# A change to a kernel

A Trainium2 kernel in raw Bass. Each change is traced through the code before it is run; then its result is given, and at the end why.

## The inputs

From the reference program:

~~~python
kernel_name = 'mk_seq_preln_d1_jaxref_r8_da3bb0'
~~~

The reference program's inputs, by name, type and shape:

~~~text
L0_attn_x: float32 [8, 512, 128]
L0_attn_Wq: float32 [128, 128]
L0_attn_bq: float32 [128]
L0_attn_Wk: float32 [128, 128]
L0_attn_bk: float32 [128]
L0_attn_Wv: float32 [128, 128]
L0_attn_bv: float32 [128]
L0_attn_Wo: float32 [128, 128]
L0_attn_bo: float32 [128]
L0_ffn_Wg_s: float32 [256, 128]
L0_ffn_Wu_s: float32 [256, 128]
L0_ffn_Wd_s: float32 [128, 256]
L0_ffn_Wg: float32 [8, 256, 128]
L0_ffn_Wu: float32 [8, 256, 128]
L0_ffn_Wd: float32 [8, 128, 256]
L0_ffn_Wr: float32 [8, 128]
L0_ffn_rb: float32 [8]
~~~

## The kernel

This version passes the check below. Parts that the changes do not touch are left out, as marked.

~~~python
from contextlib import ExitStack
import numpy as np
import concourse.bass as bass
from concourse import mybir
ALU = mybir.AluOpType
ACT = mybir.ActivationFunctionType
AX = mybir.AxisListType
F32 = mybir.dt.float32
F16 = mybir.dt.float16
U32 = mybir.dt.uint32
I32 = mybir.dt.int32
P = 128
ROWS, SEQ, DM = 8, 512, 128
HEADS, DK = 16, 8
GROUPS, PER = 4, 4
TT = SEQ // P
EXP, HID, CH = 9, 256, 2
ROUTED = EXP - 1
PAD = ROUTED + 6
# ... lines 20 to 24 left out
SIN_SCALE = -float(np.nextafter(np.float32(2.0 * np.pi / GRID), np.float32(0.0)))
# ... lines 26 to 33 left out
XSCALE, WSCALE = 256.0, 64.0
HSCALE = 16.0
UNSCALE = 1.0 / (XSCALE * WSCALE)
DOWN_UNSCALE = 1.0 / (HSCALE * WSCALE)
# ... lines 38 to 40 left out
SLOTS = 2 * GROUPS * TT
# ... lines 42 to 45 left out
TAIL = ROWS * SLOTS
# ... lines 47 to 51 left out
S_COPYO, S_OUT, S_RES, S_STATS2, S_AGGR2, S_POW2, S_APPLY2, S_XHI, S_XLO = 3, 6, 7, 8, 9, 9, 11, 14, 15
S_XT2, S_COPYX2, S_ROUTE, S_LOGIT, S_TANH, S_TOP, S_CHOOSE = 16, 17, 19, 20, 20, 21, 22
S_PREFIX, S_DISPATCH, S_SCATTER = 23, 24, 27
# ... lines 55 to 98 stand in the diff
            slots.append(a)
        a += 1
    return tiles, slots
TILES, GU_SLOT = plan()
NT = len(TILES)
# ... lines 104 to 109 left out
D_SLOT = down_slots()
HID_SLOT = GU_SLOT
ROUTED_TILES = [i for i, tile in enumerate(TILES) if tile[0] == SPARSE]
RANK = {i: r for r, i in enumerate(ROUTED_TILES)}
D_MAIN = sum(a < TAIL + 2 for a in D_SLOT)
GU_MAIN = sum(a < TAIL + 2 for a in GU_SLOT)
LAST_TILE = {}
for _i, _tile in enumerate(TILES):
    LAST_TILE[_tile[:2]] = _i
END = D_SLOT[-1] + 1
# ... lines 120 to 132 stand in the diff
Y_SLOT = [D_SLOT[i] + 1 for i in ROUTED_TILES]
LAST_RANK = [RANK[LAST_TILE[SPARSE, g]] for g in range(len(ROUTE_GROUPS))]
def gather_slots():
    taken = {scatter_slot(g, k) for g in range(len(ROUTE_GROUPS)) for k in range(SCATTERS[g])}
    out = []
    for g in range(len(ROUTE_GROUPS)):
        a, mine = Y_SLOT[LAST_RANK[g]] + 6, []
        while len(mine) < SCATTERS[g]:
            if a not in taken:
                mine.append(a)
                taken.add(a)
            a += 1
        out.append(mine)
    return out
GATHER_SLOT = gather_slots()
GATHERS_BEFORE = [sum(SCATTERS[:g]) for g in range(len(ROUTE_GROUPS))]
def combine_slot(g, row):
# ... lines 150 to 156 stand in the diff
LO_DVE = [i for i in HI_ACT if HID_SLOT[i] + 1 in _gathering or GATHER_SLOT[-1][-1] <= HID_SLOT[i] <= GATHER_SLOT[-1][-1] + 3]
HI_DVE = [i for i in range(NT) if i not in HI_ACT]
LO_POOL = [i for i in range(NT) if i not in LO_DVE]
LO_SLOT = [a + 1 if i in HI_ACT else a for i, a in enumerate(HID_SLOT)]
Y_ACT = [i for i in ROUTED_TILES if D_SLOT[i] >= TAIL + 2]
READ_DVE = [i for i in range(NT) if i not in Y_ACT]
def at(slots):
    found = {}
    for i, a in enumerate(slots):
        found.setdefault(a, []).append(i)
# ... lines 167 to 173 stand in the diff
def scatters_at(a):
    return [(g, k // (2 * TT), k // 2 % TT, k % 2) for g in range(len(ROUTE_GROUPS))
            for k in [a - scatter_slot(g, 0)] if 0 <= k < SCATTERS[g]]
def gathers_at(a):
    return [(g, k // (2 * TT), k // 2 % TT, k % 2) for g in range(len(ROUTE_GROUPS))
            for k, slot in enumerate(GATHER_SLOT[g]) if slot == a]
# ... lines 180 to 186 left out
def sine_attention_moe_kernel(nc, x, wq, bq, wk, bk, wv, bv, wo, bo, wgu, wd, wr, rb, ident, out):
    with ExitStack() as ctx:
        def sb(name, shape, dt=F32):
            return ctx.enter_context(nc.sbuf_tensor(name, shape, dt))
        def ps(name, shape):
            return ctx.enter_context(nc.psum_tensor(name, shape, F32))
        def sem(name):
            return ctx.enter_context(nc.semaphore(name))
        def sems(name, n):
            return [sem(f"{name}{i}") for i in range(n)]
        def dram(name, shape, dt):
            return nc.dram_tensor(name, shape, dt, kind="Internal").ap()
# ... lines 199 to 222 left out
        q_parts, k_parts, k_minus = (sb(n, [P, 2, SEQ], F16) for n in ("q_parts", "k_parts", "k_minus"))
        o_t = sb("o_t", [P, SEQ])
        x_pack = [sb(f"x_pack{i}", [P, TT, 2 * DM], F16) for i in range(4)]
        x2_t = [sb(f"x2_t{i}", [P, 2 * SEQ], F16) for i in range(TURNED)]
        first_q, first_k = (x2_t[i][:, :].rearrange("p (h t) -> p h t", h=2) for i in range(2))
        put_q_hi, put_q_lo, put_k_hi, put_k_lo = (
# ... lines 229 to 235 stand in the diff
        hid_lo = [sb(f"hid_lo{i}", [P, HID], F16) for i in range(HB)]
        y_sb = [sb(f"y_sb{i}", [P, DM]) for i in range(YR)]
        y_back = sb("y_back", [P, MAXN * 2 + SCATTERS[-1], DM])
        stage = [y_back[:, :, :].rearrange("p t n -> p (t n)")[:, i * WCOLS:(i + 1) * WCOLS] for i in range(2)]
        zeros = sb("zeros", [P, 2 * DM], F16)
        logit, tanh_z = sb("logit", [P, TT, ROUTED]), sb("tanh_z", [P, TT, ROUTED])
        prob, rest = sb("prob", [P, TT, PAD]), sb("rest", [P, TT, PAD])
        top8, wanted = sb("top8", [P, TT, 8]), sb("wanted", [P, TT, 8])
        mask = [sb(f"mask{i}", [P, MAXN + 1, ROUTED], F16) for i in range(2)]
        weight = [sb(f"weight{i}", [P, MAXN, ROUTED]) for i in range(2)]
        place = [[sb(f"place{i}{c}", [P, MAXN], U32) for c in "ab"] for i in range(len(ROUTE_GROUPS))]
        share = [[sb(f"share{i}{c}", [P, MAXN]) for c in "ab"] for i in range(len(ROUTE_GROUPS))]
        expert = [sb(f"expert{i}", [P, MAXT], I32) for i in range(len(ROUTE_GROUPS))]
        spread, whole = sb("spread", [P, ROUTED]), sb("whole", [P, ROUTED])
        scan = [sb(f"scan{i}", [P, 2 * ROUTED]) for i in range(4)]
        before = sb("before", [P, ROUTED])
        pos, chosen = sb("pos", [P, MAXN, ROUTED]), sb("chosen", [P, MAXN, ROUTED])
        far, both = sb("far", [P, MAXN]), sb("both", [P, MAXN])
        is_far, far_w, near_w = (sb(n, [P, MAXN, ROUTED]) for n in ("is_far", "far_w", "near_w"))
        tile_no, started, passed = sb("tile_no", [P, MAXT]), sb("started", [P, MAXT, ROUTED]), sb("passed", [P, MAXT])
# ... lines 256 to 263 stand in the diff
        magic_step, magic_rows, bias_ready = sem("magic_step"), sem("magic_rows"), sem("bias_ready")
        staged, w_hi_ready, w_split = sems("staged", 2), sem("w_hi_ready"), sem("w_split")
        stats_done, mv_done, var_ready, rstd_ready = (
            sems(n, 2) for n in ("stats_done", "mv_done", "var_ready", "rstd_ready"))
        xn_ready, xs_ready, x_hi_ready, pack_ready = (sem(n) for n in ("xn_ready", "xs_ready", "x_hi_ready", "pack_ready"))
        res_ready = sem("res_ready")
        xt1_done, xt_ready = sem("xt1_done"), sem("xt_ready")
        q_done, k_done, v_done = sem("q_done"), sem("k_done"), sem("v_done")
        qf_ready, kf_ready, v_ready = sem("qf_ready"), sem("kf_ready"), sem("v_ready")
        q_hi_ready, k_hi_ready = sem("q_hi_ready"), sem("k_hi_ready")
        q_split, k_split, k_negated = sem("q_split"), sem("k_split"), sem("k_negated")
        q_stored, k_stored = sem("q_stored"), sem("k_stored")
        puts_clear, puts_ready, put_done = sem("puts_clear"), sem("puts_ready"), sem("put_done")
        q_placed, k_placed, q_loaded, k_loaded = sem("q_placed"), sem("k_placed"), sem("q_loaded"), sem("k_loaded")
        scored, sined, summed = sem("scored"), sem("sined"), sem("summed")
        o_ready, y_done, x1_done = sem("o_ready"), sem("y_done"), sem("x1_done")
        xt2_done, x2t_ready = sem("xt2_done"), sem("x2t_ready")
        r_done, logit_ready, tanh_ready = sem("r_done"), sem("logit_ready"), sem("tanh_ready")
# ... lines 282 to 292 stand in the diff
            return x_all[:, (b * TT + t) * DM:(b * TT + t + 1) * DM]
        block = ctx.enter_context(nc.Block())
        def gu_bank(i):
            return g_banks[i % BANKS] if i >= GU_MAIN else g_ps[:, :]
        def d_bank(i):
            return (d_banks[i % BANKS] if i >= D_MAIN else d_ps[:, :])[:, 0:DM]
        def own(e):
            return ROUTED if e == 0 else e - 1
        def wait_hi(engine, i):
            if i in HI_ACT:
                engine.wait_ge(hi_by_act, HI_ACT.index(i) + 1)
            else:
                engine.wait_ge(hi_by_dve, HI_DVE.index(i) + 1)
        def wait_lo(engine, i):
            if i in LO_DVE:
                engine.wait_ge(lo_by_dve, LO_DVE.index(i) + 1)
            else:
                engine.wait_ge(lo_by_pool, LO_POOL.index(i) + 1)
        def wait_read(engine, i):
            if i in Y_ACT:
                engine.wait_ge(y_copied, Y_ACT.index(i) + 1)
            else:
                engine.wait_ge(d_read, READ_DVE.index(i) + 1)
        def back_rows(g, row):
            return 2 * MAXN if g == len(ROUTE_GROUPS) - 1 else row * 2 * TT
# ... lines 318 to 323 stand in the diff
            x_tiles = x.rearrange("b (t p) d -> p b t d", p=P)
            out_rows = out.rearrange("b (t p) d -> p b t d", p=P)
# ... lines 326 to 334 left out
            def store_q(n):
                sync.wait_ge(q_split, n + 1)
                hi, lo = (q_parts[:, i:i + 1, :] for i in range(2))
                sync.dma_start(q_four[:, 0:2], hi.broadcast_to([P, 2, SEQ])).then_inc(q_stored, 16)
                sync.dma_start(q_four[:, 2:4], lo.broadcast_to([P, 2, SEQ])).then_inc(q_stored, 16)
                sync.dma_start(q_three[:, 0:2], hi.broadcast_to([P, 2, SEQ])).then_inc(q_stored, 16)
                sync.dma_start(q_three[:, 2:3], lo).then_inc(q_stored, 16)
# ... lines 342 to 355 left out
            def stage_weights(e):
                if e >= 2:
                    sync.wait_ge(w_split, e - 1)
                mine = stage[e % 2]
# ... lines 360 to 389 stand in the diff
            sync.dma_start(bo_s[:, :], bo.partition_broadcast(P)).then_inc(ld_small, 16)
            sync.dma_start(rb_s[:, :], rb.partition_broadcast(P)).then_inc(ld_small, 16)
# ... lines 392 to 394 left out
            for a in range(END + 1):
                b, s = divmod(a, SLOTS)
                ahead = s - FIRST_SHIFT if b == 0 else s
                for r in ROWS_AT.get(a, ()):
                    load_rows(r)
                for r in Y_AT.get(a, ()):
                    store_y(r)
                if s == 2 and b + 2 < ROWS:
# ... lines 403 to 409 stand in the diff
                        store_q(b + 1)
                    if ahead == S_LOADQ:
# ... lines 412 to 416 left out
                e = prep_at(a - 2)
                if e is not None and e + 2 < EXP:
# ... lines 419 to 428 stand in the diff
                sync.wait_ge(y_stored[i], 16 * len(range(i, len(ROUTED_TILES), YR)))
        @block.tensor
        def _(pe):
# ... lines 432 to 445 left out
            def project_k(n, bank):
                if n:
                    pe.wait_ge(qf_ready, n + 1)
                if n >= 2:
                    pe.wait_ge(x1_done, n - 1)
# ... lines 451 to 458 left out
            def scores(b, u):
# ... lines 460 to 466 left out
                if b or u >= 2:
                    pe.wait_ge(sined, b * SLOTS + u - 1)
# ... lines 469 to 510 left out
            def route(j):
                pe.wait_ge(x2t_ready, j + 1)
                x_t = x2_t[j % TURNED]
                for t in range(TT):
                    here = r_ps[:, t * ROUTED:(t + 1) * ROUTED]
                    hi, lo = (x_t[:, half * SEQ + t * P:half * SEQ + (t + 1) * P] for half in range(2))
# ... lines 517 to 521 left out
            def ranks(g):
                last = ROUTE_GROUPS[g][-1]
                t0 = token_tile(g, ROUTE_GROUPS[g][0], 0)
                picked = mask[g % 2]
                pe.wait_ge(mask_ready, last + 1)
                pe.wait_ge(logit_ready, last + 1)
                pe.matmul(r_ps[:, t0 * ROUTED:(MAXN + 1) * ROUTED], upper[:, :],
                          picked[:, t0:MAXN + 1, :].rearrange("p t e -> p (t e)"), start=True, stop=False, skip_group_check=True)
                for t in range(t0, MAXN):
                    later = MAXN - t
                    mm = pe.matmul(r_ps[:, (t + 1) * ROUTED:(MAXN + 1) * ROUTED].rearrange("p (t e) -> p t e", e=ROUTED), ones[:, :],
                                   picked[:, t:t + 1, :].broadcast_to([P, later, ROUTED]),
                                   start=False, stop=(later == 1), skip_group_check=True)
                mm.then_inc(ranked, 1)
            place_of = {}
            def look_up(g, first, end):
                pe.wait_ge(experts_ready, g + 1)
                _, found = nc.values_load_multi_w_load_instructions(
                    expert[g][0:1, first:end], engines=[mybir.EngineType.PE], min_val=0, max_val=(ROUTED - 1) * P,
                    skip_runtime_bounds_check_because="tile_experts clamps the table")
# ... lines 542 to 557 stand in the diff
                pe.wait_ge(w_split, 1 if kind == SHARED else EXP)
                if i >= GU_MAIN + BANKS - 1:
                    pe.wait_ge(hid_ready, i - BANKS + 1)
                elif i:
                    pe.wait_ge(hid_ready, min(i, GU_MAIN))
                bank = gu_bank(i)
                for c in range(2 * CH):
                    here = bank[:, c * P:(c + 1) * P]
# ... lines 566 to 569 left out
                mm.then_inc(gu_done, 1)
            def down(i):
# ... lines 572 to 576 left out
                here = d_bank(i)
                for c in range(CH):
                    hi, lo = (half[i % HB][:, c * P:(c + 1) * P] for half in (hid_hi, hid_lo))
# ... lines 580 to 607 left out
            for a in range(END + 1):
                b, s = divmod(a, SLOTS)
                tail = a - TAIL
# ... lines 611 to 640 left out
                if 1 <= b < ROWS:
                    if s == S_OUT:
                        project_out(b - 1)
                    if s == S_XT2:
# ... lines 645 to 651 stand in the diff
                if tail == E_XT2:
# ... lines 653 to 658 stand in the diff
                act.wait_ge(xt1_done, n + 1)
                if n:
                    act.wait_ge(v_done, n)
                act.activation(xn_t[:, :], r_ps[:, :], ACT.Copy).then_inc(xt_ready, 1)
            def scale_q(n, bank):
# ... lines 664 to 666 left out
                act.activation(qf[:, :], bank, ACT.Identity, bias=bqs[:, 0:1], scale=float(QSCALE)).then_inc(qf_ready, 1)
            def scale_k(n, bank):
# ... lines 669 to 671 left out
                act.activation(kf[:, :], bank, ACT.Identity, bias=bks[:, 0:1], scale=KSCALE).then_inc(kf_ready, 1)
            def sine(b, u):
                k = u // 2
                act.wait_ge(scored, b * SLOTS + u + 1)
                if b or k >= RING:
                    act.wait_ge(summed, b * UNITS + k - RING + 1)
                act.activation(attn[k % RING][:, 2 * (u % 2):2 * (u % 2) + 2, :], score[u % 2][:, :, :], ACT.Sin,
                               scale=SIN_SCALE).then_inc(sined, 1)
# ... lines 680 to 684 left out
            def copy_x2(j):
                act.wait_ge(xt2_done, j + 1)
                act.activation(x2_t[j % TURNED][:, :], r_ps[:, :].bitcast(F16), ACT.Copy).then_inc(x2t_ready, 1)
            def tanh_half(j):
                act.wait_ge(logit_ready, j + 1)
                act.activation(tanh_z[:, :, :], logit[:, :, :], ACT.Tanh, scale=0.5).then_inc(tanh_ready, 1)
            def silu(i):
                act.wait_ge(gu_done, i + 1)
                if i >= 2:
                    act.wait_ge(hid_ready, i - 1)
                act.activation(gate[i % 2][:, :], gu_bank(i)[:, 0:HID], ACT.Silu, scale=UNSCALE).then_inc(gate_ready, 1)
            def hidden_hi(i):
                act.wait_ge(hid_ready, i + 1)
                act.wait_ge(down_done, i - HB + 1)
                act.activation(hid_hi[i % HB][:, :], hid[i % HR][:, :], ACT.Copy).then_inc(hi_by_act, 1)
            def copy_y(i):
                r = RANK[i]
                act.wait_ge(down_done, i + 1)
                if r >= YR:
                    act.wait_ge(y_stored[r % YR], 16 * (r // YR))
# ... lines 705 to 721 left out
            for a in range(END + 1):
                b, s = divmod(a, SLOTS)
                tail = a - TAIL
# ... lines 725 to 756 left out
        def _(dve):
# ... lines 758 to 812 left out
            def k_neg(n):
                dve.wait_ge(k_split, n + 1)
                dve.tensor_scalar(k_minus[:, :, :], k_parts[:, :, :], -1.0, None, ALU.mult).then_inc(k_negated, 1)
# ... lines 816 to 820 left out
            def place_keys(pair, bank):
                dve.wait_ge(put_done, 1 + pair if pair < 2 else 2 * pair + 1)
                dve.tensor_scalar(keys[0][:, pair, :], bank, k_rest[:, 0:1], None, ALU.add).then_inc(k_placed, 1)
            def place_queries(pair, bank):
                dve.wait_ge(put_done, 2 * pair + 2)
                dve.tensor_scalar(queries[0][:, pair, :], bank, q_rest[:, 0:1], None, ALU.add).then_inc(q_placed, 1)
# ... lines 827 to 837 left out
            def residual(j):
                dve.wait_ge(y_done, j + 1)
                dve.wait_ge(res_ready, j + 1)
                dve.tensor_tensor(x_row(j), r_ps[:, :], x_row(j), ALU.add).then_inc(x1_done, 1)
                dve.wait_ge(x1_done, j + 1)
            def pack_hi(j):
                dve.wait_ge(xs_ready, 2 * j + 2)
# ... lines 845 to 851 stand in the diff
                dve.wait_ge(x_hi_ready, j + 1)
                mine = x_pack[j % 4]
                dve.tensor_tensor(mine[:, :, DM:2 * DM], xs[:, :, :], mine[:, :, 0:DM], ALU.subtract).then_inc(pack_ready, 1)
            def logits(j):
                dve.wait_ge(r_done, j + 1)
                bias = rb_s[:, :].unsqueeze(1).broadcast_to([P, TT, ROUTED])
                dve.scalar_tensor_tensor(out=logit[:, :, :], in0=r_ps[:, 0:TT * ROUTED].rearrange("p (t e) -> p t e", t=TT),
                                         scalar=UNSCALE, in1=bias, op0=ALU.mult, op1=ALU.add).then_inc(logit_ready, 1)
            def top_two(j):
                step = 4 * j
                dve.wait_ge(tanh_ready, j + 1)
                dve.tensor_scalar(prob[:, :, 0:ROUTED], tanh_z[:, :, :], 0.5 * DOWN_UNSCALE, 0.5 * DOWN_UNSCALE, ALU.mult, ALU.add).then_inc(top_step, 1)
                dve.wait_ge(top_step, step + 1)
                for t in range(TT):
                    ins = dve.max(top8[:, t, :], prob[:, t, 0:ROUTED])
                ins.then_inc(top_step, 1)
# ... lines 868 to 883 stand in the diff
                dve.wait_ge(place_step, 13 * g + k)
            def parts(g):
                t0 = token_tile(g, ROUTE_GROUPS[g][0], 0)
                tiles, n = slice(t0, MAXN), MAXN - t0
                dve.wait_ge(ranked, g + 1)
                dve.tensor_scalar(spread[:, :], r_ps[:, MAXN * ROUTED:(MAXN + 1) * ROUTED], 63.5, 1.0 / P, ALU.add, ALU.mult).then_inc(place_step, 1)
                settle(g, 1)
                dve.tensor_scalar(whole[:, :], spread[:, :], TO_WHOLE, None, ALU.add).then_inc(place_step, 1)
                settle(g, 2)
                dve.tensor_scalar(scan[0][:, ROUTED:], whole[:, :], TO_WHOLE, None, ALU.subtract).then_inc(place_step, 1)
                settle(g, 3)
                for k in range(3):
                    dve.tensor_tensor(scan[k + 1][:, ROUTED:], scan[k][:, ROUTED:], scan[k][:, ROUTED - (1 << k):2 * ROUTED - (1 << k)], ALU.add).then_inc(place_step, 1)
                    settle(g, 4 + k)
                dve.tensor_tensor(before[:, :], scan[3][:, ROUTED:], scan[0][:, ROUTED:], ALU.subtract).then_inc(place_step, 1)
                settle(g, 7)
                dve.scalar_tensor_tensor(out=pos[:, tiles, :], in0=before[:, :].unsqueeze(1).broadcast_to([P, n, ROUTED]), scalar=float(P),
                                         in1=r_ps[:, t0 * ROUTED:MAXN * ROUTED].rearrange("p (t e) -> p t e", e=ROUTED),
                                         op0=ALU.mult, op1=ALU.add).then_inc(pos_ready, 1)
            def places(g):
                tiles = slice(token_tile(g, ROUTE_GROUPS[g][0], 0), MAXN)
                dve.wait_ge(pos_ready, g + 1)
                dve.scalar_tensor_tensor(out=chosen[:, tiles, :], in0=pos[:, tiles, :], scalar=1.0, in1=mask[g % 2][:, tiles, :],
                                         op0=ALU.add, op1=ALU.mult).then_inc(place_step, 1)
                settle(g, 8)
                dve.tensor_reduce(far[:, tiles], chosen[:, tiles, :], AX.X, ALU.max)
                dve.tensor_reduce(both[:, tiles], chosen[:, tiles, :], AX.X, ALU.add).then_inc(place_step, 1)
                settle(g, 9)
                dve.scalar_tensor_tensor(out=place[g][0][:, tiles], in0=both[:, tiles], scalar=-1.0, in1=far[:, tiles],
                                         op0=ALU.add, op1=ALU.subtract)
                dve.tensor_scalar(place[g][1][:, tiles], far[:, tiles], -1.0, None, ALU.add).then_inc(places_ready, 1)
            def tile_experts(g):
                nt = GTILES[g]
                ends = scan[3][0:1, ROUTED:].unsqueeze(1).broadcast_to([1, nt, ROUTED])
                dve.tensor_tensor(started[0:1, 0:nt, :], ends, tile_no[0:1, 0:nt].unsqueeze(2).broadcast_to([1, nt, ROUTED]), ALU.is_le).then_inc(place_step, 1)
                settle(g, 10)
                dve.tensor_reduce(passed[0:1, 0:nt], started[0:1, 0:nt, :], AX.X, ALU.add).then_inc(place_step, 1)
                settle(g, 11)
                dve.tensor_scalar(expert[g][0:1, 0:nt], passed[0:1, 0:nt], float(ROUTED - 1), float(P), ALU.min, ALU.mult).then_inc(experts_ready, 1)
            def shares(g):
                t0 = token_tile(g, ROUTE_GROUPS[g][0], 0)
                tiles, n = slice(t0, MAXN), MAXN - t0
                w = weight[g % 2][:, tiles, :]
                dve.tensor_tensor(is_far[:, tiles, :], chosen[:, tiles, :], far[:, tiles].unsqueeze(2).broadcast_to([P, n, ROUTED]), ALU.is_equal).then_inc(place_step, 1)
                settle(g, 12)
                dve.tensor_tensor(far_w[:, tiles, :], is_far[:, tiles, :], w, ALU.mult).then_inc(place_step, 1)
                settle(g, 13)
                dve.tensor_tensor(near_w[:, tiles, :], w, far_w[:, tiles, :], ALU.subtract).then_inc(shares_ready, 1)
                dve.tensor_reduce(share[g][1][:, tiles], far_w[:, tiles, :], AX.X, ALU.add)
                dve.wait_ge(shares_ready, 2 * g + 1)
                dve.tensor_reduce(share[g][0][:, tiles], near_w[:, tiles, :], AX.X, ALU.add).then_inc(shares_ready, 1)
            def hidden(i):
                dve.wait_ge(gate_ready, i + 1)
                if i >= HR:
                    wait_lo(dve, i - HR)
                dve.scalar_tensor_tensor(out=hid[i % HR][:, :], in0=gu_bank(i)[:, HID:2 * HID], scalar=UNSCALE * HSCALE, in1=gate[i % 2][:, :],
                                         op0=ALU.mult, op1=ALU.mult).then_inc(hid_ready, 1)
# ... lines 941 to 943 left out
                if i >= HB:
                    dve.wait_ge(down_done, i - HB + 1)
                dve.tensor_copy(hid_hi[i % HB][:, :], hid[i % HR][:, :]).then_inc(hi_by_dve, 1)
            def hidden_lo(i):
# ... lines 948 to 954 stand in the diff
                    r = RANK[i]
                    if r >= YR:
# ... lines 957 to 970 stand in the diff
                    dve.wait_ge(gathers_of(g, row), 16 * 2 * TT * (1 if g == len(ROUTE_GROUPS) - 1 else g + 1))
                    wait_read(dve, LAST_TILE[SHARED, j])
# ... lines 973 to 975 left out
                for t in range(TT):
                    tile = token_tile(g, j, t)
# ... lines 978 to 987 left out
            dve.tensor_tensor(magic_back[:, :], id_s[:, BACK_ROW:BACK_ROW + 1], id_s[:, 64 + BACK_ROW:64 + BACK_ROW + 1], ALU.add).then_inc(magic_step, 1)
# ... lines 989 to 991 left out
            dve.tensor_scalar(two_back[:, :], magic_back[:, :], TWO_BACK_K, None, ALU.mult).then_inc(magic_step, 1)
# ... lines 993 to 997 left out
            dve.scalar_tensor_tensor(out=magic[:, :], in0=magic_sum[:, :], scalar=TWO_MAGIC_K, in1=two_back[:, :],
                                     op0=ALU.mult, op1=ALU.subtract).then_inc(magic_step, 1)
# ... lines 1000 to 1018 left out
            for a in range(END + 1):
                b, s = divmod(a, SLOTS)
                tail = a - TAIL
# ... lines 1022 to 1057 left out
                if b + 2 < ROWS:
# ... lines 1059 to 1061 left out
                    if s == S_AGGR1:
                        norm_aggr(b + 2, 0)
                    if s in (S_APPLY1, S_APPLY1 + 1):
# ... lines 1065 to 1071 stand in the diff
                        norm_stats(j, 1)
                    if s == S_AGGR2:
                        norm_aggr(j, 1)
# ... lines 1075 to 1100 left out
                if tail == E_XHI:
                    pack_hi(ROWS - 1)
                if tail == E_XLO:
                    pack_lo(ROWS - 1)
                if tail == E_LOGIT:
                    logits(ROWS - 1)
                if tail == E_TOP:
# ... lines 1108 to 1113 stand in the diff
                for g, row in combines_at(a):
                    combine(g, row, 0)
# ... lines 1116 to 1118 left out
        def _(pool):
# ... lines 1120 to 1122 left out
            def add_bo(n):
                pool.wait_ge(xn_ready, 2 * n + 2)
                row = x_row(n).rearrange("p (t d) -> p t d", t=TT)
                pool.tensor_tensor(row, row, bo_s[:, :].unsqueeze(1).broadcast_to([P, TT, DM]), ALU.add).then_inc(res_ready, 1)
            def weights_hi(e):
                pool.wait_ge(staged[e % 2], 32 * (e // 2 + 1))
                for k in range(PIECES):
                    ins = pool.tensor_scalar(w_hi[k][:, own(e), :], stage[e % 2][:, k * P:(k + 1) * P], WSCALE, 1.0, ALU.mult, ALU.mult)
                ins.then_inc(w_hi_ready, 1)
            def hidden_lo(i):
                wait_hi(pool, i)
                pool.tensor_tensor(hid_lo[i % HB][:, :], hid[i % HR][:, :], hid_hi[i % HB][:, :], ALU.subtract).then_inc(lo_by_pool, 1)
            def scatter(g, row, t, c):
                j = ROUTE_GROUPS[g][row]
# ... lines 1137 to 1145 stand in the diff
                if (row, t, c) == (0, 0, 0):
                    for i in range(YR):
# ... lines 1148 to 1154 stand in the diff
            pool.memset(vals[1][:, :, :], 0.0).then_inc(consts, 1)
            pool.wait_ge(consts, 1)
# ... lines 1157 to 1172 left out
            pool.tensor_scalar(id16[:, :], id_s[:, :], 1.0, 1.0, ALU.mult, ALU.mult).then_inc(consts, 1)
            pool.wait_ge(ld_r, 16)
            pool.tensor_scalar(wr64[:, :], wr_s[:, :], WSCALE, 1.0, ALU.mult, ALU.mult).then_inc(table_step, 1)
            pool.wait_ge(table_step, 1)
            pool.tensor_scalar(wr_hi[:, :], wr64[:, :], 1.0, 1.0, ALU.mult, ALU.mult).then_inc(table_step, 1)
# ... lines 1178 to 1227 left out
~~~

## The check

Each version is built for the chip and then run in the instruction-level simulator with its race detector on. The run must end, and the outputs must be finite and agree with the reference within bounds. A version can fail by a data race, a semaphore race, a deadlock, NaN or inf, wrong values, a read of memory that it has not written, or a refusal by the build. The simulator fills memory that was never written with NaN and refuses most reads of bytes that still belong to an earlier tile. The race detector takes semaphore waits and drains, with what follows from them, as order. Queue order serves between TensorE's matmuls and transposes, except in the row-tile case below; on another engine it does not order a compute instruction's write after an earlier compute instruction's read, whatever the distance. It also counts as data races, when nothing orders them, two engines on one PSUM bank and 32-partition quadrant, reads included; two matmuls from different row tiles of one tiling mode into one bank and quadrant; and two Pool instructions in which different Q7 cores both read or both write the same 16 partitions, the cores being counted from each operand's start partition. A wait on an engine's compute instruction covers its earlier compute instructions. Most reads of SBUF or PSUM bytes last written under another tensor's name are refused, padding included.

## Change 1, to the kernel above

~~~diff
--- before.py
+++ after.py
@@ -55,44 +55,39 @@
 E_COPYO, E_OUT, E_RES, E_POW2, E_APPLY2, E_XHI, E_XLO = 1, 3, 3, 4, 5, 7, 8
 E_XT2, E_COPYX2, E_ROUTE, E_LOGIT, E_TANH, E_TOP, E_CHOOSE = 10, 10, 12, 12, 12, 13, 14
 E_TILES = 13
+E_PREFIX, E_DISPATCH, E_SCATTER = 15, 16, 18
 PLACE_AT = {1: 2, 3: 3, 9: 4, 11: 5, 17: 6, 19: 7}
 FIRST_SHIFT = 2
 PREP_FIRST, PREP_EVERY = 12, 4
-ROUTE_GROUPS = [(0, 1), (2, 3), (4, 5), (6,)]
-DENSE = 7
+ROUTE_GROUPS = [(0, 1), (2, 3), (4, 5), (6,), (7,)]
 GROUP_OF = {j: g for g, rows in enumerate(ROUTE_GROUPS) for j in rows}
 GTILES = [2 * TT * len(rows) + ROUTED - 1 for rows in ROUTE_GROUPS]
 MAXT = max(GTILES)
 MAXN = TT * max(len(rows) for rows in ROUTE_GROUPS)
-XT, HR, HB, YR = 5, 5, 8, 6
+XT, HR, HB, YR = 3, 5, 8, 6
 BATCH = 6
 BANKS = 3
 def token_tile(g, j, t):
     return MAXN - TT * len(ROUTE_GROUPS[g]) + TT * ROUTE_GROUPS[g].index(j) + t
 def scatter_slot(g, k):
-    return SLOTS * (ROUTE_GROUPS[g][-1] + 1) + S_SCATTER + k
+    last = ROUTE_GROUPS[g][-1]
+    return TAIL + E_SCATTER + k if last == ROWS - 1 else SLOTS * (last + 1) + S_SCATTER + k
 SCATTERS = [2 * TT * len(rows) for rows in ROUTE_GROUPS]
-SHARED, SPARSE, FULL = "shared", "sparse", "full"
+SHARED, SPARSE = "shared", "sparse"
 def plan():
-    shared = [(SLOTS * (j + 1) + S_COPYX2 + 3, (SHARED, j, t, None)) for j in range(ROWS - 1) for t in range(TT)]
-    sparse = [(scatter_slot(g, SCATTERS[g]) + 8, (SPARSE, g, i, None)) for g in range(len(ROUTE_GROUPS)) for i in range(GTILES[g])]
+    shared = [(TAIL + E_TILES if j == ROWS - 1 else SLOTS * (j + 1) + S_COPYX2 + 3, (SHARED, j, t)) for j in range(ROWS) for t in range(TT)]
+    sparse = [(scatter_slot(g, SCATTERS[g]) + 8, (SPARSE, g, i)) for g in range(len(ROUTE_GROUPS)) for i in range(GTILES[g])]
     tiles, slots = [], []
     for a in range(SLOTS + 1, TAIL, 2):
         queue = sparse if sparse and sparse[0][0] <= a else shared
         if queue and queue[0][0] <= a:
             tiles.append(queue.pop(0)[1])
             slots.append(a)
-    late = [tile for _, tile in shared]
-    dense = [(SHARED, DENSE, t, None) for t in range(TT)] + [(FULL, DENSE, t, e) for t in range(TT) for e in range(ROUTED)]
     a = TAIL
-    while sparse or late or dense:
+    while sparse or shared:
         ready = sparse and sparse[0][0] <= a
-        other = not ready or (a - TAIL) % 3 == 0
-        if late and other:
-            tiles.append(late.pop(0))
-            slots.append(a)
-        elif a >= TAIL + E_TILES and dense and other:
-            tiles.append(dense.pop(0))
+        if shared and shared[0][0] <= a and (not ready or (a - TAIL) % 8 == 0):
+            tiles.append(shared.pop(0)[1])
             slots.append(a)
         elif ready:
             tiles.append(sparse.pop(0)[1])
@@ -120,13 +115,16 @@
 def batches():
     return [(g, a, min(a + BATCH, GTILES[g])) for g in range(len(ROUTE_GROUPS)) for a in range(0, GTILES[g], BATCH)]
 BATCHES = batches()
+LOADS = [range(RANK[TILES.index((SPARSE, g, k))], RANK[TILES.index((SPARSE, g, min(k + 1, GTILES[g] - 1)))] + 1)
+         for g in range(len(ROUTE_GROUPS)) for k in range(0, GTILES[g], 2)]
+LOAD_OF = {r: n for n, ranks in enumerate(LOADS) for r in ranks}
 def row_slots():
     out = []
-    for r, i in enumerate(ROUTED_TILES):
-        g = TILES[i][1]
+    for n, ranks in enumerate(LOADS):
+        g = TILES[ROUTED_TILES[ranks[0]]][1]
         a = scatter_slot(g, SCATTERS[g]) + 1
-        if r >= XT:
-            a = max(a, GU_SLOT[ROUTED_TILES[r - XT]] + 1)
+        if n >= XT:
+            a = max(a, GU_SLOT[ROUTED_TILES[LOADS[n - XT][-1]]] + 1)
         out.append(max(a, out[-1]) if out else a)
     return out
 ROW_SLOT = row_slots()
@@ -150,7 +148,7 @@
     last = GATHER_SLOT[g][2 * TT * (row + 1) - 1]
     if g == len(ROUTE_GROUPS) - 1:
         return last + 6
-    return max(last + 8, TAIL + 16) if last + 8 >= TAIL else last + 8
+    return max(last + 8, TAIL + 24) if last + 8 >= TAIL else last + 8
 END = max(END, combine_slot(len(ROUTE_GROUPS) - 1, 0) + 3)
 HI_ACT = [i for i, a in enumerate(HID_SLOT) if a >= TAIL + 2]
 _gathering = {a for slots in GATHER_SLOT for a in slots}
@@ -167,7 +165,7 @@
     return found
 GU_AT, D_AT, HID_AT, LO_AT = at(GU_SLOT), at(D_SLOT), at(HID_SLOT), at(LO_SLOT)
 ROWS_AT, Y_AT = at(ROW_SLOT), at(Y_SLOT)
-BATCH_AT = at([GU_SLOT[TILES.index((SPARSE, g, first, None))] - 1 for g, first, _ in BATCHES])
+BATCH_AT = at([GU_SLOT[TILES.index((SPARSE, g, first))] - 1 for g, first, _ in BATCHES])
 TURNED = 6
 for _j in range(ROWS - TURNED):
     assert GU_SLOT[LAST_TILE[SHARED, _j]] < SLOTS * (_j + TURNED + 1) + S_XT2
@@ -229,7 +227,7 @@
             x_pack[i][:, :, :].rearrange("p t n -> p (t n)").rearrange("p (j m) -> p j m", j=PAIRS) for i in range(4))
         q_rest, k_rest = sb("q_rest", [P, 1]), sb("k_rest", [P, 1])
         w_hi, w_lo = ([sb(f"{n}{k}", [P, EXP, P], F16) for k in range(PIECES)] for n in ("w_hi", "w_lo"))
-        xt = [sb(f"xt{i}", [P, 2, P], F16) for i in range(XT)]
+        xt = [sb(f"xt{i}", [P, 2, 2 * P], F16) for i in range(XT)]
         gate = [sb(f"gate{i}", [P, HID]) for i in range(2)]
         hid = [sb(f"hid{i}", [P, HID]) for i in range(HR)]
         hid_hi = [sb(f"hid_hi{i}", [P, HID], F16) for i in range(HB)]
@@ -256,8 +254,8 @@
         lane = sb("lane", [P, P])
         q_three, k_three = (dram(n, (P, 3, SEQ), F16) for n in ("q_three", "k_three"))
         q_four, k_four = (dram(n, (P, 4, SEQ), F16) for n in ("q_four", "k_four"))
-        x_sorted = [dram(f"x_sorted{i}", (MAXT * P, 2 * DM), F16) for i in range(2)]
-        y_sorted = [dram(f"y_sorted{i}", (MAXT * P, DM), F32) for i in range(2)]
+        x_sorted = [dram(f"x_sorted{i}", (MAXT * P, 2 * DM), F16) for i in range(3)]
+        y_sorted = [dram(f"y_sorted{i}", (n * P, DM), F32) for i, n in enumerate((MAXT, MAXT, GTILES[-1]))]
         ld_x0, ld_x1, ld_x, ld_id, ld_qk, ld_wv, ld_small, ld_wo, ld_r = (
             sem(n) for n in ("ld_x0", "ld_x1", "ld_x", "ld_id", "ld_qk", "ld_wv", "ld_small", "ld_wo", "ld_r"))
         zeroed, lanes, consts, table_step = sem("zeroed"), sem("lanes"), sem("consts"), sem("table_step")
@@ -282,11 +280,13 @@
         top_step, mask_ready, weight_ready = sem("top_step"), sem("mask_ready"), sem("weight_ready")
         ranked, pos_ready, place_step, places_ready, experts_ready, shares_ready = (
             sem(n) for n in ("ranked", "pos_ready", "place_step", "places_ready", "experts_ready", "shares_ready"))
-        cleared, scattered, gathered = sem("cleared"), sem("scattered"), sems("gathered", 3)
+        cleared, scattered, gathered = sem("cleared"), sems("scattered", 2), sems("gathered", 3)
         xt_loaded, y_stored = sems("xt_loaded", XT), sems("y_stored", YR)
         gu_done, gate_ready, hid_ready, hi_by_dve, hi_by_act, lo_by_pool, lo_by_dve, down_done, d_read, y_copied = (
             sem(n) for n in ("gu_done", "gate_ready", "hid_ready", "hi_by_dve", "hi_by_act", "lo_by_pool", "lo_by_dve", "down_done", "d_read", "y_copied"))
         half_summed, combined, out_stored = sem("half_summed"), sem("combined"), sem("out_stored")
+        def sorted_at(g):
+            return 2 if g == len(ROUTE_GROUPS) - 1 else g % 2
         def x_row(b):
             return x_all[:, b * TT * DM:(b + 1) * TT * DM]
         def x_tile(b, t):
@@ -318,6 +318,8 @@
         def gathers_of(g, row):
             return gathered[2 if g == len(ROUTE_GROUPS) - 1 else row]
         def scattered_by(g):
+            if g == len(ROUTE_GROUPS) - 1:
+                return 16 * SCATTERS[g]
             return 16 * (GATHERS_BEFORE[g] + SCATTERS[g])
         @block.sync
         def _(sync):
@@ -360,30 +362,29 @@
                 sync.dma_start(mine[:, 0:2 * HID], wgu[e]).then_inc(staged[e % 2], 16)
                 sync.dma_start(mine[:, 2 * HID:].rearrange("p (c n) -> p c n", c=CH),
                                wd[e].rearrange("(c p) n -> p c n", p=P)).then_inc(staged[e % 2], 16)
-            def load_rows(r):
-                _, g, tile, _ = TILES[ROUTED_TILES[r]]
-                sync.wait_ge(scattered, scattered_by(g))
-                if r >= XT:
-                    sync.wait_ge(gu_done, ROUTED_TILES[r - XT] + 1)
-                sync.dma_start_transpose(xt[r % XT][:, :, :], x_sorted[g % 2][tile * P:(tile + 1) * P, :]).then_inc(xt_loaded[r % XT], 16)
+            def load_rows(n):
+                ranks = LOADS[n]
+                _, g, tile = TILES[ROUTED_TILES[ranks[0]]]
+                sync.wait_ge(scattered[g == len(ROUTE_GROUPS) - 1], scattered_by(g))
+                if n >= XT:
+                    sync.wait_ge(gu_done, ROUTED_TILES[LOADS[n - XT][-1]] + 1)
+                sync.dma_start_transpose(xt[n % XT][:, :, 0:len(ranks) * P],
+                                         x_sorted[sorted_at(g)][tile * P:(tile + len(ranks)) * P, :]).then_inc(xt_loaded[n % XT], 16)
             def clear(i):
                 sync.wait_ge(zeroed, 1)
                 sync.dma_start(x_sorted[i].rearrange("(t p) n -> p t n", p=P),
                                zeros[:, :].unsqueeze(1).broadcast_to([P, MAXT, 2 * DM])).then_inc(cleared, 16)
             def store_y(r):
                 i = ROUTED_TILES[r]
-                _, g, tile, _ = TILES[i]
-                if tile == 0 and g >= 2:
+                _, g, tile = TILES[i]
+                if tile == 0 and 2 <= g < len(ROUTE_GROUPS) - 1:
                     for row in range(len(ROUTE_GROUPS[g - 2])):
                         sync.wait_ge(gathered[row], 16 * 2 * TT * (g - 1))
                 wait_read(sync, i)
-                sync.dma_start(y_sorted[g % 2][tile * P:(tile + 1) * P, :], y_sb[r % YR][:, :]).then_inc(y_stored[r % YR], 16)
+                sync.dma_start(y_sorted[sorted_at(g)][tile * P:(tile + 1) * P, :], y_sb[r % YR][:, :]).then_inc(y_stored[r % YR], 16)
             def store_row(j, count):
                 sync.wait_ge(combined, count)
                 sync.dma_start(out_rows[:, j], x_row(j).rearrange("p (t d) -> p t d", t=TT)).then_inc(out_stored, 16)
-            def store_last(t):
-                wait_read(sync, TILES.index((FULL, DENSE, t, ROUTED - 1)))
-                sync.dma_start(out_rows[:, DENSE, t], x_tile(DENSE, t)).then_inc(out_stored, 16)
             load_x(0, ld_x0)
             sync.dma_start(wv_s[:, :], wv).then_inc(ld_wv, 16)
             sync.dma_start(bv_s[:, :], bv.partition_broadcast(P)).then_inc(ld_small, 16)
@@ -403,7 +404,7 @@
                     load_x(b + 2, ld_x)
                 if a in (PREP_FIRST - 6, PREP_FIRST - 4):
                     stage_weights((a - PREP_FIRST + 6) // 2)
-                if a in (SLOTS + 16, SLOTS + 18):
+                if a in (SLOTS + 16, SLOTS + 18, SLOTS + 20):
                     clear((a - SLOTS - 16) // 2)
                 if b + 1 < ROWS:
                     if ahead == S_STOREQ:
@@ -419,10 +420,7 @@
                     stage_weights(e + 2)
                 for g, row in combines_at(a - 2):
                     store_row(ROUTE_GROUPS[g][row], combined_rows(g, row))
-                for t in range(TT):
-                    if D_SLOT[TILES.index((FULL, DENSE, t, ROUTED - 1))] == a:
-                        store_last(t)
-            sync.wait_ge(out_stored, 16 * (ROWS - 1 + TT))
+            sync.wait_ge(out_stored, 16 * ROWS)
             sync.wait_ge(q_stored, 64 * (ROWS - 1))
             sync.wait_ge(k_stored, 64 * (ROWS - 1))
             for i in range(YR):
@@ -542,16 +540,17 @@
                 for k, value in enumerate(found):
                     place_of[g, first + k] = value
             def piece(i, part):
-                kind, row, t, e = TILES[i]
+                kind, row, t = TILES[i]
                 if kind == SPARSE:
                     return part[:, :, :].rearrange("p e n -> p (e n)")[:, bass.ds(place_of[row, t], P)]
-                return part[:, own(e + 1 if kind == FULL else 0), :]
+                return part[:, own(0), :]
             def gate_up(i):
-                kind, row, t, e = TILES[i]
+                kind, row, t = TILES[i]
                 if kind == SPARSE:
-                    r = RANK[i]
-                    pe.wait_ge(xt_loaded[r % XT], 16 * (r // XT + 1))
-                    hi, lo = xt[r % XT][:, 0, :], xt[r % XT][:, 1, :]
+                    n = LOAD_OF[RANK[i]]
+                    first = (RANK[i] - LOADS[n][0]) * P
+                    pe.wait_ge(xt_loaded[n % XT], 16 * (n // XT + 1))
+                    hi, lo = (xt[n % XT][:, half, first:first + P] for half in range(2))
                 else:
                     pe.wait_ge(x2t_ready, row + 1)
                     hi, lo = (x2_t[row % TURNED][:, half * SEQ + t * P:half * SEQ + (t + 1) * P] for half in range(2))
@@ -645,7 +644,7 @@
                         xt2(b - 1)
                     if s == S_ROUTE:
                         route(b - 1)
-                    if s == S_PREFIX and b - 1 in GROUP_OF and ROUTE_GROUPS[GROUP_OF[b - 1]][-1] == b - 1:
+                    if s == S_PREFIX and ROUTE_GROUPS[GROUP_OF[b - 1]][-1] == b - 1:
                         ranks(GROUP_OF[b - 1])
                 if tail == E_OUT:
                     project_out(ROWS - 1)
@@ -653,6 +652,8 @@
                     xt2(ROWS - 1)
                 if tail == E_ROUTE:
                     route(ROWS - 1)
+                if tail == E_PREFIX:
+                    ranks(len(ROUTE_GROUPS) - 1)
         @block.scalar
         def _(act):
             def copy_xt(n):
@@ -845,7 +846,7 @@
                 if j == 0:
                     dve.wait_ge(consts, 3)
                 if j >= 4:
-                    dve.wait_ge(scattered, scattered_by(GROUP_OF[j - 4]))
+                    dve.wait_ge(scattered[0], scattered_by(GROUP_OF[j - 4]))
                     dve.wait_ge(xt2_done, j - 3)
                 dve.tensor_copy(x_pack[j % 4][:, :, 0:DM], xs[:, :, :]).then_inc(x_hi_ready, 1)
             def pack_lo(j):
@@ -868,16 +869,15 @@
                 dve.wait_ge(top_step, step + 2)
                 dve.tensor_copy(wanted[:, :, 0:2], top8[:, :, 0:2]).then_inc(top_step, 1)
             def choose(j):
-                g = GROUP_OF.get(j, len(ROUTE_GROUPS))
-                t0 = token_tile(g, j, 0) if j in GROUP_OF else 0
+                g = GROUP_OF[j]
+                t0 = token_tile(g, j, 0)
                 step = 4 * j
                 dve.wait_ge(top_step, step + 3)
                 for t in range(TT):
                     ins = dve.match_replace(rest[:, t, :], wanted[:, t, :], prob[:, t, :], -2.0)
                 ins.then_inc(top_step, 1)
                 dve.wait_ge(top_step, step + 4)
-                if j in GROUP_OF:
-                    dve.tensor_scalar(mask[g % 2][:, t0:t0 + TT, :], rest[:, :, 0:ROUTED], -1.5, None, ALU.is_lt).then_inc(mask_ready, 1)
+                dve.tensor_scalar(mask[g % 2][:, t0:t0 + TT, :], rest[:, :, 0:ROUTED], -1.5, None, ALU.is_lt).then_inc(mask_ready, 1)
                 dve.scalar_tensor_tensor(out=weight[g % 2][:, t0:t0 + TT, :], in0=rest[:, :, 0:ROUTED], scalar=-1.5,
                                          in1=prob[:, :, 0:ROUTED], op0=ALU.is_lt, op1=ALU.mult).then_inc(weight_ready, 1)
             def settle(g, k):
@@ -948,7 +948,7 @@
                 wait_hi(dve, i)
                 dve.tensor_tensor(hid_lo[i % HB][:, :], hid[i % HR][:, :], hid_hi[i % HB][:, :], ALU.subtract).then_inc(lo_by_dve, 1)
             def read_down(i):
-                kind, row, t, e = TILES[i]
+                kind, row, t = TILES[i]
                 dve.wait_ge(down_done, i + 1)
                 here = d_bank(i)
                 if kind == SPARSE:
@@ -957,14 +957,8 @@
                         dve.wait_ge(y_stored[r % YR], 16 * (r // YR))
                     dve.tensor_copy(y_sb[r % YR][:, :], here).then_inc(d_read, 1)
                     return
-                if kind == FULL:
-                    dve.wait_ge(weight_ready, ROWS)
-                    wait_read(dve, TILES.index((FULL, row, t, e - 1) if e else (SHARED, row, t, None)))
-                    scale = weight[len(ROUTE_GROUPS) % 2][:, t, e:e + 1]
-                else:
-                    dve.wait_ge(x1_done, row + 1)
-                    scale = DOWN_UNSCALE
-                dve.scalar_tensor_tensor(out=x_tile(row, t), in0=here, scalar=scale, in1=x_tile(row, t), op0=ALU.mult, op1=ALU.add).then_inc(d_read, 1)
+                dve.wait_ge(x1_done, row + 1)
+                dve.scalar_tensor_tensor(out=x_tile(row, t), in0=here, scalar=DOWN_UNSCALE, in1=x_tile(row, t), op0=ALU.mult, op1=ALU.add).then_inc(d_read, 1)
             def combine(g, row, c):
                 j = ROUTE_GROUPS[g][row]
                 if c == 0:
@@ -1065,7 +1059,7 @@
                         norm_first(b + 2, (0, 1) if s == S_APPLY1 else (2, 3))
                 if 1 <= b < ROWS:
                     j = b - 1
-                    last = j in GROUP_OF and ROUTE_GROUPS[GROUP_OF[j]][-1] == j
+                    last = ROUTE_GROUPS[GROUP_OF[j]][-1] == j
                     if s == S_RES:
                         residual(j)
                     if s == S_STATS2:
@@ -1108,6 +1102,14 @@
                     top_two(ROWS - 1)
                 if tail == E_CHOOSE:
                     choose(ROWS - 1)
+                if tail == E_DISPATCH:
+                    parts(len(ROUTE_GROUPS) - 1)
+                if tail == E_DISPATCH + 1:
+                    places(len(ROUTE_GROUPS) - 1)
+                if tail == E_DISPATCH + 2:
+                    tile_experts(len(ROUTE_GROUPS) - 1)
+                if tail == E_DISPATCH + 7:
+                    shares(len(ROUTE_GROUPS) - 1)
                 e = prep_at(a - 1)
                 if e is not None:
                     split_weights(e)
@@ -1137,9 +1139,9 @@
                 tile = token_tile(g, j, t)
                 if (row, t, c) == (0, 0, 0):
                     pool.wait_ge(places_ready, g + 1)
-                    pool.wait_ge(cleared, 32)
-                pool.indirect_dma_start(out=x_sorted[g % 2], out_offset=bass.IndirectOffsetOnAxis(ap=place[g][c][:, tile:tile + 1], axis=0),
-                                        in_=x_pack[j % 4][:, t, :], in_offset=None).then_inc(scattered, 16)
+                    pool.wait_ge(cleared, 48)
+                pool.indirect_dma_start(out=x_sorted[sorted_at(g)], out_offset=bass.IndirectOffsetOnAxis(ap=place[g][c][:, tile:tile + 1], axis=0),
+                                        in_=x_pack[j % 4][:, t, :], in_offset=None).then_inc(scattered[g == len(ROUTE_GROUPS) - 1], 16)
             def gather(g, row, t, c):
                 j = ROUTE_GROUPS[g][row]
                 tile = token_tile(g, j, t)
@@ -1148,7 +1150,7 @@
                         pool.wait_ge(y_stored[i], 16 * len(range(i, LAST_RANK[g] + 1, YR)))
                     if 0 < g < len(ROUTE_GROUPS) - 1:
                         pool.wait_ge(combined, combined_rows(g - 1, len(ROUTE_GROUPS[g - 1]) - 1))
-                pool.indirect_dma_start(out=y_back[:, back_rows(g, row) + 2 * t + c, :], out_offset=None, in_=y_sorted[g % 2],
+                pool.indirect_dma_start(out=y_back[:, back_rows(g, row) + 2 * t + c, :], out_offset=None, in_=y_sorted[sorted_at(g)],
                                         in_offset=bass.IndirectOffsetOnAxis(ap=place[g][c][:, tile:tile + 1], axis=0)).then_inc(gathers_of(g, row), 16)
             pool.memset(minus_half[:, :], -0.5)
             pool.memset(vals[0][:, :, :], 0.0)
~~~

### Trace

1. The diff, in order.
- Constants: `E_PREFIX, E_DISPATCH, E_SCATTER = 15, 16, 18`; row 7 becomes group 4 (`(7,)`); `XT` goes from 5 to 3.
- `scatter_slot` and `plan`: the FULL tiles go and tail order changes.
- `LOADS`/`row_slots`: one transposing load per pair of tiles.
- `combine_slot` floor: TAIL+16 becomes TAIL+24.
- `BATCH_AT`: tuple shape only.
- `xt`: `[P, 2, 256]` F16, three of them.
- DRAM: a third `x_sorted` and a third `y_sorted`.
- `scattered` becomes two semaphores; `sorted_at` and `scattered_by` follow.
- SP: `load_rows`, `store_y`, a third `clear`, final wait 16*8; `store_last` goes.
- PE: `piece`, `gate_up`, `ranks(4)` in the tail.
- DVE: `pack_hi` wait, `choose`, `read_down`, tail `parts`/`places`/`tile_experts`/`shares`.
- Pool: `cleared` 48, semaphore and buffer choice in scatter and gather.

2. Slot plan. SLOTS=32, TAIL=256. GTILES=[23,23,23,15,15]. Scatters for groups 0 to 3 start at 91, 155, 219 and 251; group 4 starts at 274 and ends at 281. Sparse tiles become ready at 115, 179, 243, 267 and 290. Group 1 takes 179..223; group 2 takes 243..255, which is 7 tiles. In the tail, shared tiles go at 256, 264, 272, 280 (row 6) and 288, 296, 304 (row 7, ready at 269). Group 2 ends at 274, group 3 runs 275..291, group 4 runs 292..308, and the last shared tile lands at 309. The loop ends and all 131 tiles are placed.

3. Do pair loads cover every tile once? For 23 tiles, k=0,2,..,22; the last is `min(23, 22)`, a single. For 15, k=14 is single. Ranks are contiguous because the sparse queue is ordered. `gate_up` uses `first = (RANK[i] - LOADS[n][0]) * P`, so 0 or 128, inside 256. Load n goes to xt[n%3] and counts to 16*(n//3+1); one load is outstanding per semaphore, since the next waits `gu_done` of the last tile in load n-3. That wait also closes the write after PE's read. A pair writes `[128, 2, 256]` from 256 rows of 256 F16; a single writes `[128, 2, 128]` with row step 256. Two-byte dtype, rows a multiple of 16, SBUF destination, SP queue: these meet four of the DMA transpose constraints that the Trainium skill lists on its DMA page. All transposes stay on one queue.

4. Can a `scattered[0]` wait be met by a later group's increments? Group 2's load waits 16*48; group 3 scatters at 251 after `places_ready` 4. `places(3)` on DVE follows `hidden` of group 2's tile at 243, which needs `xt_loaded`, hence the 768 reached. So the order is chained. Group 4 has `scattered[1]`, waiting for 128, and only its eight scatters increment it. `pack_hi(7)` waits `scattered_by(1)`=512 on `scattered[0]`.

5. Buffer reuse. x_sorted[1] for group 3 overwrites group 1: its loads were consumed by tiles ending at 223, before `places(3)` near 249. x_sorted[2] is used only by group 4 and is cleared: SP slots 48, 50, 52 give i=0,1,2, and Pool waits 48. y_sorted[1]: `store_y` of group 3 tile 0 waits `gathered[0]` and `gathered[1]` at 256, groups 0 and 1. Group 2 cannot supply those counts, as its gather waits `combined` of group 1. y_sorted[2] holds 15*128 rows and all 15 tiles are stored before its gather.

6. Gather semaphores. Group 3 moves to `gathered[0]`; its combine waits 16*8*4=512, being 8 gathers from each of groups 0 to 3 row 0. Its `y_back` rows 0..7 were group 2's; `0 < g < 4` now includes 3, so it waits for group 2's last combine. Group 4 uses rows 16..23 of 24 and `gathered[2]`, count 128.

7. Does that new wait deadlock Pool? Let d be the distance from gate_up to down. Group 2's gathers run 281+d..296+d if they clear slots 274..281 (d≥1), so its second row combines at 304+d. Group 3's gathers run 298+d..305+d, so Pool blocks before DVE combines. Does DVE then need a Pool `hidden_lo`? `LO_DVE` takes every HI_ACT tile with HID_SLOT+1 in a gather slot, so tiles whose low half falls in 298+d..305+d are done by DVE. Earlier Pool low halves precede the gather. DVE therefore reaches the combine unaided. The combine's later phases and `down_slots` are left out, but `store_row` at a-2 fits a second phase one slot later, still within the range.

8. Group 1's second combine: gathers skip 251..258, ending at slot 259, so 267 becomes 280. Group 2's gather from about 282 waits for it; the DVE work up to 281 needs only earlier Pool work. That closes too.

9. Tail dispatch. `route(7)` at 268, `logits` 268, `choose` 270, `ranks(4)` 271, waiting `mask_ready` 8 (now incremented for every row) and `logit_ready` 8. So r_ps is not overwritten before it is read. `parts(4)` at 272 waits `ranked` 5. `settle(4, k)` waits 52+k; four groups of 13 have gone before. mask[0] and weight[0] slices 4..7 were last read by group 2, whose reads on DVE are covered by settles and by `shares_ready` 5. mask[0]'s row MAXN served groups 0 and 2 already. `scan`, `chosen`, `far` writes each follow a waited instruction.

10. Pool at 274 waits `places_ready` 5 from DVE 273, which is also after `pack_lo(7)`; x_pack[3] is therefore complete. SP's group 4 load at 283 or later waits those scatters, while Pool's following gathers need SP stores only at earlier slots. No cycle.

11. Removed waits. FULL's `weight_ready` and chained `wait_read` go with FULL. Shared tiles on one (row, t) occur once and still wait `x1_done`; combine waits `wait_read` on the last shared tile. `out_stored` 128 matches eight `store_row` calls.

12. Space: xt 2560 to 3072 bytes per partition, plus 64, 64 and 92 for a fifth place, share and expert: 732 more. The total cannot be formed. PE lookup values rise from 84 to 99 in batches of at most 6; how registers are released is not shown.

13. No fault follows from the printed lines. The riskiest new access is group 3's gather into y_back rows 0..7; `pool.wait_ge(combined, ...)` orders it, and `LO_DVE` keeps that wait from forming a cycle. Left-out down slots and build limits carry the remaining risk. A pass is expected.

Verdict before the run: it passes the check (chance of passing: 80 in 100).

### Result

The version passed the check.

## Why change 1 passed

A near version failed with a semaphore race:

~~~text
SemaphoreRace: Pool (I-12561) increments semaphore 176:scattered from 896 to 912 and is not ordered after SP (I-479)'s wait for it >= 896, which can be met by Pool (I-12492) (incremented it to 784), Pool (I-12495) (incremented it to 800), Pool (I-12500) (incremented it to 816), Pool (I-12503) (incremented it to 832), Pool (I-12508) (incremented it to 848), Pool (I-12513) (incremented it to 864), Pool (I-12518) (incremented it to 880), Pool (I-12521) (incremented it to 896) and also by Pool (I-12495) (incremented it to 800), Pool (I-12500) (incremented it to 816), Pool (I-12503) (incremented it to 832), Pool (I-12508) (incremented it to 848), Pool (I-12513) (incremented it to 864), Pool (I-12 [cut]
~~~

From that version to this one (the hunks that bear on the fault; one other is left out):

~~~diff
--- before.py
+++ after.py
@@ -281,5 +281,5 @@
         ranked, pos_ready, place_step, places_ready, experts_ready, shares_ready = (
             sem(n) for n in ("ranked", "pos_ready", "place_step", "places_ready", "experts_ready", "shares_ready"))
-        cleared, scattered, gathered = sem("cleared"), sem("scattered"), sems("gathered", 3)
+        cleared, scattered, gathered = sem("cleared"), sems("scattered", 2), sems("gathered", 3)
         xt_loaded, y_stored = sems("xt_loaded", XT), sems("y_stored", YR)
         gu_done, gate_ready, hid_ready, hi_by_dve, hi_by_act, lo_by_pool, lo_by_dve, down_done, d_read, y_copied = (
@@ -319,4 +319,6 @@
             return gathered[2 if g == len(ROUTE_GROUPS) - 1 else row]
         def scattered_by(g):
+            if g == len(ROUTE_GROUPS) - 1:
+                return 16 * SCATTERS[g]
             return 16 * (GATHERS_BEFORE[g] + SCATTERS[g])
         @block.sync
@@ -364,5 +366,5 @@
                 ranks = LOADS[n]
                 _, g, tile = TILES[ROUTED_TILES[ranks[0]]]
-                sync.wait_ge(scattered, scattered_by(g))
+                sync.wait_ge(scattered[g == len(ROUTE_GROUPS) - 1], scattered_by(g))
                 if n >= XT:
                     sync.wait_ge(gu_done, ROUTED_TILES[LOADS[n - XT][-1]] + 1)
@@ -845,5 +847,5 @@
                     dve.wait_ge(consts, 3)
                 if j >= 4:
-                    dve.wait_ge(scattered, scattered_by(GROUP_OF[j - 4]))
+                    dve.wait_ge(scattered[0], scattered_by(GROUP_OF[j - 4]))
                     dve.wait_ge(xt2_done, j - 3)
                 dve.tensor_copy(x_pack[j % 4][:, :, 0:DM], xs[:, :, :]).then_inc(x_hi_ready, 1)
@@ -1140,5 +1142,5 @@
                     pool.wait_ge(cleared, 48)
                 pool.indirect_dma_start(out=x_sorted[sorted_at(g)], out_offset=bass.IndirectOffsetOnAxis(ap=place[g][c][:, tile:tile + 1], axis=0),
-                                        in_=x_pack[j % 4][:, t, :], in_offset=None).then_inc(scattered, 16)
+                                        in_=x_pack[j % 4][:, t, :], in_offset=None).then_inc(scattered[g == len(ROUTE_GROUPS) - 1], 16)
             def gather(g, row, t, c):
                 j = ROUTE_GROUPS[g][row]
~~~

It could most easily break at SP's group 3 load. That load waits for `scattered[0]` at 16*(48+8) = 896, while group 4 scatters in slots 274 to 281. The first group 3 tile stands at slot 275 and `places(4)` at 273, so no tile of group 3 orders group 4's scatters after that wait.

The near version had one `scattered`. Its message names SP's wait for 896, the eight Pool increments 784 to 896 that should meet it, and a ninth, 896 to 912. Eight is group 3's scatter count, so the ninth is group 4's first. Here `then_inc(scattered[g == len(ROUTE_GROUPS) - 1], 16)` sends it to another semaphore. `scattered_by` restarts that count at 16*8 = 128, and the load and `pack_hi` waits follow.

Groups 0 to 3 may share: group 3's scatters wait `places_ready` 4, and DVE reaches `places(3)` only after `hidden` of group 2's tile at 243, which needs the 768 wait passed.

The rule behind the message: an increment that a wait does not count must be ordered after that wait, or after the increments that the wait counts. The Trainium skill's DMA page gives the ground: completions of DMAs in flight on one semaphore can fill each other's counts.

On a chip. No chip run of this version is shown, and a pass in the simulator leaves that open.

The trace in hindsight. Step 4 decided it: it gives `scattered[1]` only group 4's eight increments and chains the earlier groups through `xt_loaded`. It did not say that this chain would be missing for group 4 against the 896 wait; step 13 named the `y_back` gather as riskiest instead.

The recounts hold: 131 tiles, waits of 768, 512 and 128, 732 added bytes, 99 lookup values. Steps 4, 5, 7 and 8 lean on left-out lines: the main-loop slot of `places(3)`, the body of `down_slots` and the later part of `combine`.

The pass settles step 12's doubts about space and PE registers as far as the build goes, and step 7's doubt about a Pool and DVE cycle in the simulator.

To carry over. When a group is added to a chain of indirect DMAs that share a counting semaphore, check that its first increment is ordered after every earlier group's wait on that semaphore, or after the increments that such a wait counts. If not, look for a separate semaphore with its own count.
